# A change to a kernel

A Trainium2 kernel in raw Bass. Each change is traced through the code before it is run; then its result is given, and at the end why.

## The inputs

From the reference program:

~~~python
kernel_name = 'mk_vit_tower_d1_tok_img768_r4_a4e7ed'
~~~

The reference program's inputs, by name, type and shape:

~~~text
x: float32 [16, 3, 64, 64]
L0_tok_W0: float32 [64, 48]
L0_tok_b0: float32 [64]
L0_tok_W1: float32 [64, 192]
L0_tok_b1: float32 [64]
L0_tok_W2: float32 [64, 768]
L0_tok_b2: float32 [64]
L0_tok_Wf: float32 [192, 192]
L0_tok_bf: float32 [192]
L0_tok_idx0: int32 [4096]
L0_tok_idx1: int32 [1024]
L0_tok_idx2: int32 [256]
L0_attn_w_qkv: float32 [192, 576]
L0_attn_w_out: float32 [192, 192]
L0_attn_b_out: float32 [192]
L0_attn_ln_g: float32 [192]
L0_attn_ln_b: float32 [192]
L0_ffn_Wr: float32 [16, 192]
L0_ffn_W1: float32 [16, 192, 768]
L0_ffn_b1: float32 [16, 768]
L0_ffn_W2: float32 [16, 768, 192]
L0_ffn_b2: float32 [16, 192]
~~~

## The kernel

This version passes the check below. Parts that the changes do not touch are left out, as marked.

~~~python
import concourse.bass as bass
from concourse import mybir
from contextlib import ExitStack
def vit_tower(nc, x0, x1, x2, w0t, w1t, w2t, b012, wft, bf, idx0, idx1, idx2, w_qkv, w_out, b_out, ln_g, ln_b,
              wrt, ew1, eb1, ew2, eb2, c_ident, c_tri, c_interp1, c_interp2, c_iota, out):
    fp32, bf16, i32 = mybir.dt.float32, mybir.dt.bfloat16, mybir.dt.int32
    ALU, ACT, AX = mybir.AluOpType, mybir.ActivationFunctionType, mybir.AxisListType
    ds = bass.ds
    P = 128
    B, T, E = out.shape
    TT = T // P
    NT = B * TT
    GP = 16
    C0, C1, C2 = (a.shape[1] // B for a in (x0, x1, x2))
    T1, T2 = idx1.shape[0] // GP, idx2.shape[0] // GP
    EM = w0t.shape[1]
    KH = E // 2
    HD, HEADS = 16, E // 16
    U, HU = 4, HEADS // 4
    HH = HEADS // 2
    NPART = 3
# ... lines 22 to 28 stand in the diff
    PAIRS = TOPK * NT
    NTILE = PAIRS + NE - 1
    CG = 8
    EPS = 1e-5
    SCALE = 1.0 / HD ** 0.5
# ... lines 34 to 39 stand in the diff
    ctx = ExitStack()
    with ctx:
        def sb(name, shape, dt=fp32):
            return ctx.enter_context(nc.sbuf_tensor(name, shape, dt))
        def ps(name, shape):
# ... lines 45 to 47 left out
        ident = sb("ident", [P, P])
        ident16 = sb("ident16", [P, P], bf16)
        tri = sb("tri", [P, P])
        tri16 = sb("tri16", [P, P], bf16)
        ones16 = sb("ones16", [P, P], bf16)
# ... lines 53 to 68 stand in the diff
        bout_b = sb("bout_b", [P, E])
        lng_b = sb("lng_b", [P, E])
        lnb_b = sb("lnb_b", [P, E])
        i0 = sb("i0", [P, TT, GP], i32)
        i1 = sb("i1", [P, T1 * GP // P], i32)
        i2 = sb("i2", [P, T2 * GP // P], i32)
        n_shared, n_pixels = 17800, 5840
        shared = sb("shared", [P, n_shared])
        pixels = sb("pixels", [P, n_pixels])
        def carve(memory, size):
            at = [0]
            def part(shape, dt=fp32):
                n = 1
                for d in shape[1:]:
                    n *= d
                if dt == bf16:
                    n //= 2
                a = memory[0:shape[0], at[0]:at[0] + n]
                at[0] += n
                assert at[0] <= size
                if dt != fp32:
                    a = a.bitcast(dt)
                names = "abcd"[:len(shape) - 1]
                if len(shape) == 2:
                    return a
                return a.rearrange(f"p ({' '.join(names)}) -> p {' '.join(names)}",
                                   **dict(zip(names[1:], shape[2:])))
            return part
        early_pixels = carve(pixels, n_pixels)
        g2 = early_pixels([P, T2 * GP // P, B * C2])
# ... lines 99 to 110 stand in the diff
        rs1 = sb("rs1", [P, TT])
        var1 = sb("var1", [P, TT])
        xn1 = sb("xn1", [P, TT, E])
        x1T = sb("x1T", [KH, 2, T])
# ... lines 115 to 120 stand in the diff
        negmax = sb("negmax", [P, TT, HEADS])
        nmr = sb("nmr", [P, 2, TT, HH])
# ... lines 123 to 128 stand in the diff
        onT = sb("onT", [KH, 2 * T])
        yb = sb("yb", [P, TT, E])
        st2 = sb("st2", [P, TT, 6])
        mv2 = sb("mv2", [P, TT, 2])
        rs2 = sb("rs2", [P, TT])
        var2 = sb("var2", [P, TT])
        yn = sb("yn", [P, TT, E])
        yg = sb("yg", [P, TT, E])
        yl = sb("yl", [P, TT, E])
# ... lines 138 to 141 left out
        xrow = sb("xrow", [P, NT, E])
        x2T = sb("x2T", [KH, 2 * T])
        lg = sb("lg", [P, NT, NE])
        x2c = sb("x2c", [P, TT, E])
        padrow = sb("padrow", [P, E])
        tokid_i = sb("tokid_i", [P, NT], i32)
        padid_i = sb("padid_i", [P, NTILE], i32)
        late = carve(shared, n_shared)
        onehot = carve(pixels, n_pixels)
# ... lines 151 to 185 left out
        w2b = [late([P, FC, E]) for p in range(2)]
        b2b = [late([P, E]) for p in range(2)]
        NB = 4
        xt = [late([P, E]) for b in range(NB)]
# ... lines 190 to 195 left out
        ysum = [late([P, E]) for b in range(NB)]
        CT, NC = 4, NT // 4
        pair1 = carve(shared, n_shared)([P, NT, E])
        BK = ps("BK", [P, 8, 512])
        S, ST, M0, M1 = BK[:, 0:HU, :], BK[:, HU:2 * HU, :], BK[:, 6, :], BK[:, 7, :]
# ... lines 201 to 219 stand in the diff
            step(-1, 1, True, True, False, False, False)
            step(0, 0, True, True, True, False, False)
            step(1, 1, True, True, True, True, False)
            step(2, 0, True, True, True, True, True)
            with eng.Fori(1, B // 2 - 2) as k:
                step(2 * k + 1, 1, True, True, True, True, True)
                step(2 * k + 2, 0, True, True, True, True, True)
            step(B - 3, (B - 3) % 2, True, True, True, True, True)
            step(B - 2, (B - 2) % 2, False, True, True, True, True)
            step(B - 1, (B - 1) % 2, False, False, True, True, True)
            step(B, B % 2, False, False, False, True, True)
            step(B + 1, (B + 1) % 2, False, False, False, False, True)
        def apart(eng):
            eng.wait_ge(s["ld_const"], n_const)
        def more(n):
            return not isinstance(n, int) or n + 1 < B
        def half(i, p):
            return (i - p) // 2
        def wait_prev(eng, which, count):
            if not (isinstance(count, int) and count <= 0):
                eng.wait_ge(which, count)
        def tile_at(k, n):
            return k + n // 4, n % 4
        def moe_loads(sp):
            sp.wait_ge(s["r_tab"], 1)
            def expert(t):
                return sp.value_load(tab[0:1, ds(t, 1)], min_val=0, max_val=NE - 1)
            def fresh(t):
                if isinstance(t, int) and t < 2:
                    return None
                return sp.value_load(r_new[0:1, ds(t, 1)], min_val=0, max_val=1)
            def first(t, p):
                e, new = expert(t), fresh(t)
                wait_prev(sp, s["m_s1"], t - 1)
                sp.dma_start(w1b[p][0:KH, :, :], ew1[ds(e, 1), :, :].rearrange("a (c p) f -> p (a c) f", p=KH),
                             cond=new) \
                    .then_inc(s[f"m_wa{p}"], 16)
                sp.dma_start(w1b[p][KH:KH + 1, 1, :], eb1[ds(e, 1), :], cond=new).then_inc(s[f"m_wa{p}"], 16)
            def second(t, p):
                e, new = expert(t), fresh(t)
                wait_prev(sp, s["m_s2"], t - 1)
                sp.dma_start(w2b[p][:, :, :], ew2[ds(e, 1), :, :].rearrange("a (c p) d -> p (a c) d", p=P),
# ... lines 262 to 264 left out
                sp.dma_start(b2b[p][:, :], eb2[ds(e, 1), :].rearrange("a d -> (a d)").partition_broadcast(P),
# ... lines 266 to 278 left out
            for c in range(NC):
                at = slice(c * CT, (c + 1) * CT)
# ... lines 281 to 288 left out
        def moe_tensor(pe):
            pe.wait_ge(s["r_cnt"], 1)
            f = r_cnt[:, :, :].rearrange("p t e -> p (t e)")
            nc.tensor.matmul(M0, tri16[:, :], f, start=True, stop=True).then_inc(s["pe_rank"], 1)
            nc.tensor.matmul(M1, ones16[:, :], f, start=True, stop=True).then_inc(s["pe_tot"], 1)
# ... lines 294 to 356 left out
        def moe_vector(dve):
# ... lines 358 to 367 left out
            dve.wait_ge(s["dve_lg"], B)
# ... lines 369 to 384 left out
            V.tensor_tensor(r_cnt[:, :, :], r_hot[0][:, :, :], r_hot[1][:, :, :], ALU.add).then_inc(s["r_cnt"], 1)
# ... lines 386 to 420 left out
            for c in range(PAIRS // CG):
                b, at = c % 2, slice(c * CG, (c + 1) * CG)
# ... lines 423 to 453 left out
            def biased(q, r):
# ... lines 455 to 458 left out
                V.tensor_tensor(ysum[r][:, :], Y[p], b2b[p][:, :], ALU.add).then_inc(s["m_y"], 1)
# ... lines 460 to 470 left out
            for c in range(NC):
                dve.wait_ge(s[f"ld_p{c}"], 32)
                for k, rows in ((0, xrow), (1, pair1)):
                    for t in range(c * CT, (c + 1) * CT):
                        last = V.scalar_tensor_tensor(hr[:, t, :], rows[:, t, :], r_gate[k][:, t:t + 1], hr[:, t, :],
                                                      ALU.mult, ALU.add)
# ... lines 477 to 479 left out
        def moe_gpsimd(pool):
            tok = r_id[:, :, :].rearrange("p k t -> p (k t)")
            for c in range(PAIRS // CG):
# ... lines 483 to 485 left out
                nc.gpsimd.tensor_tensor(oh_v[c % 2][:, :, :], oh_hi[c % 2][:, :, :],
                                        tok[:, c * CG:(c + 1) * CG].unsqueeze(2).to_broadcast([P, CG, NTILE]),
                                        ALU.mult).then_inc(s["oh_id"], 1)
            pool.wait_ge(s["r_meta"], 2)
            pool.wait_ge(s["ld_pad"], 16)
            pool.wait_ge(s["st_x2"], 16)
            def rows(t):
# ... lines 493 to 501 left out
            for t in range(NB):
                rows(t)
            for t in range(NTILE):
                if t + NB < NTILE:
                    rows(t + NB)
                place(t)
        @block.sync
        def _(sp):
            sp.dma_start(i0[:, :, :], idx0.rearrange("(c p g) -> p c g", c=TT, g=GP)).then_inc(s["ld_idx0"], 16)
            sp.dma_start(i2[:, :], idx2.rearrange("(p c) -> p c", p=P)).then_inc(s["ld_idx2"], 16)
# ... lines 512 to 521 stand in the diff
                (bout_b[:, :], b_out.partition_broadcast(P)), (lng_b[:, :], ln_g.partition_broadcast(P)),
                (lnb_b[:, :], ln_b.partition_broadcast(P)),
# ... lines 524 to 532 stand in the diff
                sp.wait_ge(s["act_nmT"], 2 * i + v + 1)
                sp.dma_start(qs[p][KS:KM, v * HH:(v + 1) * HH, :], nmT[:, v, :]).then_inc(s[f"ld_mx{v}"], 16)
            def st_qk(n, p, which):
                apart(sp)
                sp.wait_ge(s["pool_k3" if which else "pool_q3"], n + 1)
                sp.dma_start(qk_d[p, which].rearrange("b (c r) t -> r b c t", r=KH), qk[:, which, :, :, :]) \
                    .then_inc(s[f"st_qk{p}"], 16)
            def ld_qk(p, m, which):
                sp.wait_ge(s[f"st_qk{p}"], 32 * m + 16 * which + 16)
                src = qk_d[p, which]
                if which:
                    for at, part in enumerate(KPART):
                        sp.dma_start(ks[p][at * HD:(at + 1) * HD, :, :],
                                     src[part].rearrange("(d h) t -> d h t", d=HD)).then_inc(s[f"ld_qk{p}"], 16)
                    return
                at = 0
                for nq in range(NPART, 0, -1):
# ... lines 550 to 559 stand in the diff
                    a_mx(i, p, 0)
                if tb:
                    m = half(n, q)
                    st_qk(n, q, 0)
                    ld_qk(q, m, 0)
                    st_qk(n, q, 1)
                if att:
# ... lines 567 to 576 stand in the diff
            sp.dma_start(g1_d.rearrange("(p c) n -> p c n", p=P), g1r[:, :, :]).then_inc(s["st_g1"], 16)
# ... lines 578 to 584 stand in the diff
            moe_loads(sp)
# ... lines 586 to 627 stand in the diff
                for c in range(2):
                    for t in range(TT):
                        last = transpose(M0[0:KH, (c * TT + t) * P:(c * TT + t + 1) * P],
                                         xn1[:, t, c * KH:(c + 1) * KH], P)
                last.then_inc(s["pe_x1T"], 1)
            def f_qk(n, which, free, done):
                pe.wait_ge(free, n + 1)
                for h in range(2):
                    at = which * E + h * KH
                    for c in range(2):
                        last = nc.tensor.matmul(M0[0:KH, h * T:(h + 1) * T], wqkv[:, c, at:at + KH], x1T[:, c, :],
                                                start=(c == 0), stop=(c == 1))
                last.then_inc(done, 1)
            def f_v(n):
                pe.wait_ge(s["dve_k"], n + 1)
                for t in range(TT):
                    for c in range(2):
                        last = nc.tensor.matmul(M0[:, t * E:(t + 1) * E], x1T[:, c, t * P:(t + 1) * P],
                                                wqkv[:, c, 2 * E:3 * E], start=(c == 0), stop=(c == 1))
                last.then_inc(s["pe_v"], 1)
            def a_s(i, p, u):
                if u == 0:
                    pe.wait_ge(s[f"ld_qk{p}"], N_QK * half(i, p) + N_QK)
                wait_prev(pe, s["dve_max"], U * i + u)
                for t in range(TT):
                    for a in range(HU):
                        h = HU * u + a
                        last = nc.tensor.matmul(S[:, a, t * T:(t + 1) * T], qs[p][0:KS, h, t * P:(t + 1) * P],
                                                ks[p][0:KS, h, :], start=True, stop=True)
                last.then_inc(s["pe_s"], 1)
            def a_nmT(i, v):
# ... lines 659 to 663 left out
                last.then_inc(s["pe_nmT"], 1)
            def a_st(i, p, u):
                if u % 2 == 0:
                    pe.wait_ge(s[f"ld_mx{u // 2}"], 16 * (i + 1))
                wait_prev(pe, s["act_exp"], U * i + u)
                for t in range(TT):
                    for a in range(HU):
                        h = HU * u + a
                        last = nc.tensor.matmul(ST[:, a, t * T:(t + 1) * T], ks[p][:, h, t * P:(t + 1) * P],
                                                qs[p][:, h, :], start=True, stop=True)
                last.then_inc(s["pe_st"], 1)
            def a_pv(i, p, u):
                if u == 0:
                    pe.wait_ge(s["act_v"], i + 1)
                pe.wait_ge(s["act_exp"], U * i + u + 1)
                for t in range(TT):
                    for a in range(HU):
                        last = nc.tensor.matmul(M1[32 * a:32 * a + 32, 0:T], v[p][:, t, HU * u + a, :],
                                                pT[u % 2][:, a, t * T:(t + 1) * T],
                                                start=(t == 0), stop=(t == TT - 1))
                last.then_inc(s["pe_pv"], 1)
            def b_oT(j, t):
                if t == 0:
                    pe.wait_ge(s["act_oT"], U * j + U)
# ... lines 688 to 691 left out
                last.then_inc(s["pe_oT"], 1)
            def b_onT(j):
# ... lines 694 to 699 left out
                last.then_inc(s["pe_onT"], 1)
            def b_y(j):
                pe.wait_ge(s["act_onT"], j + 1)
                for t in range(TT):
                    for c in range(2):
                        last = nc.tensor.matmul(M1[:, t * E:(t + 1) * E],
                                                onT[:, (c * TT + t) * P:(c * TT + t + 1) * P], wo[:, c, :],
                                                start=(c == 0), stop=(c == 1))
                last.then_inc(s["pe_yat"], 1)
            def b_x2T(j):
# ... lines 710 to 714 left out
                last.then_inc(s["pe_x2T"], 1)
            def b_lg(j):
# ... lines 717 to 722 left out
                last.then_inc(s["pe_lg"], 1)
            def step(i, p, ta, tb, att, clo, fin):
                n2, n, j, j2 = i + 2, i + 1, i - 1, i - 2
                if att:
                    a_s(i, p, 0)
                if clo:
                    pe.wait_ge(s["act_oT"], U * j + 3)
# ... lines 730 to 734 left out
                if att:
# ... lines 736 to 738 left out
                if tb:
                    f_qk(n, 0, s["act_x1T"], s["pe_q"])
                if att:
# ... lines 742 to 745 left out
                if tb:
                    f_qk(n, 1, s["dve_q"], s["pe_k"])
                if att:
                    a_s(i, p, 3)
                if clo:
                    if att:
                        pe.wait_ge(s["act_nmT"], 2 * i + 1)
                    b_onT(j)
                if att:
                    a_st(i, p, 0)
# ... lines 756 to 762 stand in the diff
                if att:
                    pe.wait_ge(s["dve_yb"], j + 1) if clo else pe.wait_ge(s["act_nmT"], 2 * i + 1)
                    a_nmT(i, 1)
                    a_st(i, p, 1)
                if ta:
# ... lines 768 to 784 stand in the diff
                    elif clo:
                        pe.wait_ge(s["dve_yb"], j + 1)
                    b_x2T(j2)
                if att:
                    a_st(i, p, 2)
                if ta:
                    f_h(n2)
                if fin:
                    b_lg(j2)
                if att:
# ... lines 795 to 821 stand in the diff
                nc.scalar.activation(x1T[:, :, :].rearrange("p c t -> p (c t)"), M0[0:KH, :], ACT.Copy) \
                    .then_inc(s["act_x1T"], 1)
            def f_qk(n, p, which, scale, ready, done):
                act.wait_ge(ready, n + 1)
                if which == 0:
                    wait_prev(act, s[f"st_qk{1 - p}"], 32 * half(n + 1, 1 - p))
                nc.scalar.activation(qk[:, which, 0, :, :].rearrange("p h t -> p (h t)"), M0[0:KH, :], ACT.Copy,
                                     scale=scale).then_inc(done, 1)
            def f_qk2(n, which, ready, done):
                act.wait_ge(ready, n + 1)
                nc.scalar.activation(qk[:, which, 1, :, :].rearrange("p h t -> p (h t)"), qkr[which][:, :], ACT.Copy) \
                    .then_inc(done, 1)
            def f_v(n, p):
                act.wait_ge(s["pe_v"], n + 1)
                wait_prev(act, s["pe_pv"], U * (n - 1))
                nc.scalar.activation(v[p][:, :, :, 0:HD],
                                     M0[:, 0:TT * E].rearrange("p (t h d) -> p t h d", t=TT, d=HD), ACT.Copy) \
                    .then_inc(s["act_v"], 1)
            def a_nmT(i, v):
                act.wait_ge(s["pe_nmT"], 2 * i + v + 1)
                nc.scalar.activation(nmT[:, v, :], M1[0:NPART * HH, 0:T], ACT.Copy).then_inc(s["act_nmT"], 1)
            def a_exp(i, u):
                act.wait_ge(s["pe_st"], U * i + u + 1)
                wait_prev(act, s["pe_pv"], U * i + u - 1)
                nc.scalar.activation(pT[u % 2][:, :, :], ST[:, :, :], ACT.Exp).then_inc(s["act_exp"], 1)
            def a_oT(i, u):
                act.wait_ge(s["pe_pv"], U * i + u + 1)
                if u == 0:
                    wait_prev(act, s["pe_oT"], TT * i)
                nc.scalar.activation(oT[:, u, :], M1[0:HU * 32, 0:T], ACT.Copy).then_inc(s["act_oT"], 1)
            def b_onT(j):
                act.wait_ge(s["pe_onT"], j + 1)
                wait_prev(act, s["pe_yat"], j)
                nc.scalar.activation(onT[:, :], M1[0:KH, :], ACT.Copy).then_inc(s["act_onT"], 1)
            def b_x2T(j):
                act.wait_ge(s["pe_x2T"], j + 1)
                wait_prev(act, s["pe_lg"], j)
                nc.scalar.activation(x2T[:, :], M1[0:KH, :], ACT.Copy).then_inc(s["act_x2T"], 1)
            def step(i, p, ta, tb, att, clo, fin):
                n2, n, j, j2 = i + 2, i + 1, i - 1, i - 2
                if clo:
                    a_oT(j, 3)
                if tb:
                    f_x1T(n)
                    f_qk(n, 1 - p, 0, SCALE, s["pe_q"], s["act_q"])
                if att:
                    a_nmT(i, 0)
                if tb:
                    f_qk2(n, 0, s["dve_q"], s["act_q2"])
                    f_qk(n, 1 - p, 1, 1.0, s["pe_k"], s["act_k"])
# ... lines 872 to 875 left out
                if att:
# ... lines 877 to 879 left out
                if att:
                    a_nmT(i, 1)
                    a_exp(i, 1)
                if ta:
# ... lines 884 to 918 stand in the diff
                last.then_inc(done_st, 1)
                apart(dve)
                dve.wait_ge(done_st, n + 1)
                for t in range(TT):
                    last = nc.vector.bn_aggr(mv[:, t, :], st[:, t, :])
                last.then_inc(done_mv, 1)
            def normalize(dst, src, mv, rs):
                for t in range(TT):
                    last = nc.vector.tensor_scalar(dst(t), src(t), mv[:, t, 0:1], rs[:, t:t + 1],
                                                   ALU.subtract, ALU.mult)
                return last
# ... lines 930 to 936 stand in the diff
                dve.wait_ge(s["dve_h"], n + 1)
                wait_prev(dve, s["pool_rs1"], n)
                norm_stats(lambda t: hr[:, ds(TT * n + t, 1), :].rearrange("p a e -> p (a e)"),
                           st1, mv1, s["dve_st1"], s["dve_mv1"], n)
            def f_x1(n):
                dve.wait_ge(s["pool_rs1"], n + 1)
                wait_prev(dve, s["pe_x1T"], n)
                normalize(lambda t: xn1[:, t, :], lambda t: hr[:, ds(TT * n + t, 1), :].rearrange("p a e -> p (a e)"),
                          mv1, rs1).then_inc(s["dve_x1"], 1)
            def f_qk(n, which, scale, ready, done):
                dve.wait_ge(ready, n + 1)
                nc.vector.scalar_tensor_tensor(qkr[which][:, :], M0[0:KH, :], scale,
                                               qk[:, which, 0, :, :].rearrange("p h t -> p (h t)"),
                                               ALU.mult, ALU.subtract).then_inc(done, 1)
            def a_max(i, u):
                dve.wait_ge(s["pe_s"], U * i + u + 1)
# ... lines 953 to 957 left out
            def b_on(j, t):
                dve.wait_ge(s["pe_oT"], TT * j + t + 1)
                if t == 0:
                    wait_prev(dve, s["pe_onT"], j)
# ... lines 962 to 964 left out
                nc.vector.tensor_tensor(on[:, t, :, :], m[:, :, 0:HD],
                                        rden[:, t, :].unsqueeze(2).to_broadcast([P, HEADS, HD]), ALU.mult) \
                    .then_inc(s["dve_on"], 1)
            def b_yb(j):
                dve.wait_ge(s["pe_yat"], j + 1)
                nc.vector.tensor_tensor(yb[:, :, :], M1[:, 0:TT * E].rearrange("p (t e) -> p t e", e=E),
                                        bout_b[:, :].unsqueeze(1).to_broadcast([P, TT, E]), ALU.add) \
# ... lines 972 to 976 left out
            def b_yn(j):
                dve.wait_ge(s["pool_rs2"], j + 1)
                wait_prev(dve, s["pool_h2"], j)
                normalize(lambda t: yn[:, t, :], lambda t: yb[:, t, :], mv2, rs2).then_inc(s["dve_yn"], 1)
            def b_stats(j):
                apart(dve)
                dve.wait_ge(s["pool_h2"], j + 1)
                wait_prev(dve, s["pool_rs3"], j)
                norm_stats(lambda t: hr[:, ds(TT * j + t, 1), :].rearrange("p a e -> p (a e)"),
                           st3, mv3, s["dve_st3"], s["dve_mv3"], j)
            def b_x2(j):
                dve.wait_ge(s["pool_rs3"], j + 1)
                wait_prev(dve, s["pool_r"], j)
                wait_prev(dve, s["pe_x2T"], j)
                normalize(lambda t: x2c[:, t, :], lambda t: hr[:, ds(TT * j + t, 1), :].rearrange("p a e -> p (a e)"),
                          mv3, rs3).then_inc(s["dve_x2"], 1)
            def b_lg(j):
                dve.wait_ge(s["pe_lg"], j + 1)
                nc.vector.tensor_copy(lg[:, ds(TT * j, TT), :], M1[:, 0:TT * NE].rearrange("p (t e) -> p t e", e=NE)) \
                    .then_inc(s["dve_lg"], 1)
            def step(i, p, ta, tb, att, clo, fin):
                n2, n, j, j2 = i + 2, i + 1, i - 1, i - 2
# ... lines 999 to 1006 left out
                if tb:
                    f_qk(n, 0, SCALE, s["act_q"], s["dve_q"])
                if att:
                    a_max(i, 2)
                if tb:
                    f_qk(n, 1, 1.0, s["act_k"], s["dve_k"])
                if att:
# ... lines 1014 to 1022 left out
                if ta:
                    f_h(n2)
                if fin:
                    b_lg(j2)
                if ta:
                    f_hst(n2)
                if clo:
                    b_stats(j)
                if ta:
                    f_x1(n2)
# ... lines 1033 to 1035 left out
        def _(pool):
            nc.gpsimd.memset(mhalf[:, :], -0.5)
            nc.gpsimd.memset(epsc[:, :], EPS)
            nc.gpsimd.memset(padrow[:, :], 0.0).then_inc(s["pool_init"], 1)
            pool.wait_ge(s["pool_init"], 1)
            nc.gpsimd.iota(padid_i[:, :], [[P, NTILE]], base=FIRST + NTOK + 1, channel_multiplier=1) \
                .then_inc(s["pool_init"], 1)
            nc.gpsimd.iota(tokid_i[:, :], [[1, NT]], base=1, channel_multiplier=NT).then_inc(s["pool_init"], 1)
            pool.wait_ge(s["ld_idx2"], 16)
            for c in range(T2 * GP // P):
                nc.gpsimd.indirect_dma_start(g2[:, c, :], None, x2,
                                             bass.IndirectOffsetOnAxis(i2[:, c:c + 1], 0)).then_inc(s["ga2"], 16)
            pool.wait_ge(s["ld_idx1"], 16)
            for c in range(T1 * GP // P):
                nc.gpsimd.indirect_dma_start(g1r[:, c, :], None, x1,
                                             bass.IndirectOffsetOnAxis(i1[:, c:c + 1], 0)).then_inc(s["ga1"], 16)
            pool.wait_ge(s["ld_idx0"], 16)
            for c in range(TT):
                for g in range(GP):
                    nc.gpsimd.indirect_dma_start(g0[:, c, g, :], None, x0,
                                                 bass.IndirectOffsetOnAxis(i0[:, c, g:g + 1], 0)) \
                        .then_inc(s["ga0"], 16)
            pool.wait_ge(s["ga0"], 16 * TT * GP)
            pool.wait_ge(s["ld_g1"], 16)
# ... lines 1060 to 1066 stand in the diff
            def rsqrt(rs, mv, var, ready, free, added, done, n):
                pool.wait_ge(ready, n + 1)
                wait_prev(pool, free, n)
                nc.gpsimd.tensor_tensor(var[:, :], mv[:, :, 1], epsc[:, :], ALU.add).then_inc(added, 1)
# ... lines 1071 to 1077 left out
            def a_nm(i, v):
                pool.wait_ge(s["dve_max"], U * i + 2 * v + 2)
                wait_prev(pool, s["pe_nmT"], 2 * i)
                m, rest, at = negmax[:, :, v * HH:(v + 1) * HH], nmr[:, v, :, :], NPART * (2 * i + v)
                one = ones[:, 0:TT * HH].rearrange("p (t h) -> p t h", t=TT)
                nc.gpsimd.tensor_tensor(nm[:, v, :, 0, :], m, one, ALU.mult).then_inc(s["pool_nmp"], 1)
                pool.wait_ge(s["pool_nmp"], at + 1)
                nc.gpsimd.tensor_tensor(rest, m, nm[:, v, :, 0, :], ALU.subtract).then_inc(s["pool_nmp"], 1)
                pool.wait_ge(s["pool_nmp"], at + 2)
                nc.gpsimd.tensor_tensor(nm[:, v, :, 1, :], rest, one, ALU.mult).then_inc(s["pool_nmp"], 1)
                pool.wait_ge(s["pool_nmp"], at + 3)
                nc.gpsimd.tensor_tensor(nm[:, v, :, 2, :], rest, nm[:, v, :, 1, :], ALU.subtract) \
                    .then_inc(s["pool_nm"], 1)
            def step(i, p, ta, tb, att, clo, fin):
                n2, n, j, j2 = i + 2, i + 1, i - 1, i - 2
                if att:
# ... lines 1094 to 1096 left out
                if att:
# ... lines 1098 to 1100 left out
                if clo:
                    hj = hr[:, ds(TT * j, TT), :]
                    rsqrt(rs2, mv2, var2, s["dve_mv2"], s["dve_yn"], s["pool_var2"], s["pool_rs2"], j)
                    pool.wait_ge(s["dve_yn"], j + 1)
                    nc.gpsimd.tensor_tensor(yg[:, :, :], yn[:, :, :], lng_b[:, :].unsqueeze(1).to_broadcast([P, TT, E]),
                                            ALU.mult).then_inc(s["pool_ln"], 1)
                    pool.wait_ge(s["pool_ln"], 2 * j + 1)
                    nc.gpsimd.tensor_tensor(yl[:, :, :], yg[:, :, :], lnb_b[:, :].unsqueeze(1).to_broadcast([P, TT, E]),
                                            ALU.add).then_inc(s["pool_ln"], 1)
                    pool.wait_ge(s["pool_ln"], 2 * j + 2)
                    nc.gpsimd.tensor_tensor(hj, hj, yl[:, :, :], ALU.add).then_inc(s["pool_h2"], 1)
                    apart(pool)
                    pool.wait_ge(s["pool_h2"], j + 1)
                if fin:
                    hj2 = hr[:, ds(TT * j2, TT), :]
                    pool.wait_ge(s["dve_x2"], j2 + 1)
                    nc.gpsimd.tensor_copy(xrow[:, ds(TT * j2, TT), :], x2c[:, :, :])
                    nc.gpsimd.tensor_tensor(hj2, hj2, x2c[:, :, :], ALU.add).then_inc(s["pool_r"], 1)
                if ta:
                    rsqrt(rs1, mv1, var1, s["dve_mv1"], s["dve_x1"], s["pool_var1"], s["pool_rs1"], n2)
# ... lines 1121 to 1138 left out
def kernel(**inputs):
# ... lines 1140 to 1145 left out
    B, C, H, _ = x.shape
    T, P = 256, 128
# ... lines 1148 to 1176 left out
~~~

## The check

Each version is built for the chip and then run in the instruction-level simulator with its race detector on. The run must end, and the outputs must be finite and agree with the reference within bounds. A version can fail by a data race, a semaphore race, a deadlock, NaN or inf, wrong values, a read of memory that it has not written, or a refusal by the build. The simulator fills memory that was never written with NaN and refuses most reads of bytes that still belong to an earlier tile.

## Change 1, to the kernel above

~~~diff
--- before.py
+++ after.py
@@ -22,7 +22,10 @@
     QPART, KPART = (0, 1, 2, 0, 1, 0), (0, 0, 0, 1, 1, 2)
     KS = len(QPART) * HD
     KM = KS + NPART
-    NX1, NX2 = GP * C1 // KH, GP * C2 // KH
+    X0, X1, X2 = GP * C0, GP * C1, GP * C2
+    NX1, NX2 = X1 // KH, X2 // P
+    G1, B2 = GP // NX1, P // T2
+    assert X0 + T2 + T1 == P
     NE, _, FF = ew1.shape
     FC = FF // P
     TOPK = 2
@@ -34,6 +37,7 @@
     x2_d = nc.dram_tensor("x2_rows", ((NT + 1) * P, E), fp32).ap()
     g1_d = nc.dram_tensor("level1_patches", (idx1.shape[0], x1.shape[1]), fp32).ap()
     g2_d = nc.dram_tensor("level2_patches", (idx2.shape[0], x2.shape[1]), fp32).ap()
+    o2_d = nc.dram_tensor("level2_rows", (B * T2, E), fp32).ap()
     qk_d = nc.dram_tensor("qk_parts", (2, 2, NPART, E, T), bf16).ap()
     NTOK, FIRST = NT * P, NT * P + P
     pair_d = nc.dram_tensor("pair_rows", (FIRST + NTOK + NTILE * P, E), fp32).ap()
@@ -53,16 +57,18 @@
         ones = sb("ones", [P, P])
         mhalf = sb("mhalf", [P, TT])
         epsc = sb("epsc", [P, TT])
-        bd = sb("bd", [P, P])
-        rr = sb("rr", [P, T])
-        bd2 = sb("bd2", [P, EM])
-        rr2 = sb("rr2", [P, T])
+        w0s = sb("w0s", [X0, EM])
         w1s = sb("w1s", [KH, NX1, EM])
-        w2s = sb("w2s", [KH, NX2, EM])
-        bias01 = sb("bias01", [P, 1])
-        bias2 = sb("bias2", [EM, 1])
-        wfa = sb("wfa", [P, E])
-        wfb = sb("wfb", [EM + 1, E])
+        w2s = sb("w2s", [P, NX2, EM])
+        wf = sb("wf", [EM, 3, E])
+        bcol = sb("bcol", [EM, 3])
+        brep = sb("brep", [EM, 3, P])
+        bf_b = sb("bf_b", [P, E])
+        wT = sb("wT", [EM, X2 + X1 + X0])
+        w1f = sb("w1f", [KH, NX1, E])
+        w0f = sb("w0f", [X0, E])
+        hbias = sb("hbias", [P, E])
+        hl = sb("hl", [P, T])
         wqkv = sb("wqkv", [KH, 2, 3 * E])
         wo = sb("wo", [KH, 2, E])
         wr = sb("wr", [KH, 2, NE])
@@ -99,12 +105,8 @@
         g1r = early_pixels([P, T1 * GP // P, B * C1])
         g0 = early_pixels([P, TT, GP, B * C0])
         g1 = carve(pixels, n_pixels)([T1, GP, B * C1])
+        hrow = carve(pixels, n_pixels)([P, B, E])
         xs0 = sb("xs0", [P, TT, GP, C0])
-        xs1 = sb("xs1", [T1, GP, C1])
-        xs2 = [sb(f"xs2{p}", [T2, GP, C2]) for p in range(2)]
-        x12T = sb("x12T", [KH, NX1 * T1 + NX2 * T2])
-        y01 = sb("y01", [P, T])
-        y2 = sb("y2", [EM + 1, T])
         hr = sb("hr", [P, NT, E])
         st1 = sb("st1", [P, TT, 6])
         mv1 = sb("mv1", [P, TT, 2])
@@ -115,6 +117,9 @@
         early = carve(shared, n_shared)
         qk = early([KH, 2, NPART, 2, T], bf16)
         qkr = [early([KH, 2 * T]) for which in range(2)]
+        x2r = early([P, B // B2, X2])
+        x2Ts = early([P, B // B2, NX2, P])
+        o2s = early([P, B // B2, E])
         qs = [early([KM, HEADS, T], bf16) for p in range(2)]
         ks = [early([KM, HEADS, T], bf16) for p in range(2)]
         v = [sb(f"v{p}", [P, TT, HEADS, 2 * HD]) for p in range(2)]
@@ -123,6 +128,8 @@
         nm = sb("nm", [P, 2, TT, NPART, HH], bf16)
         nmT = sb("nmT", [NPART * HH, 2, T], bf16)
         pT = [early([P, HU, 2 * T]) for p in range(2)]
+        x1Ts = early([KH, B, NX1, T1])
+        w2f = sb("w2f", [P, NX2, E])
         oT = sb("oT", [HU * 32, U, T])
         rden = sb("rden", [P, TT, HEADS])
         on = sb("on", [P, TT, HEADS, HD])
@@ -201,19 +208,19 @@
         H = [BK[:, 2 * p:2 * p + 2, :].rearrange("p b n -> p (b n)")[:, 0:FF] for p in range(2)]
         XT = [BK[:, 4 + p, :] for p in range(2)]
         Y = [BK[:, 6 + p, 0:E] for p in range(2)]
-        names = ("ld_const ld_idx0 ld_idx1 ld_idx2 ga0 ga1 ga2 ld_w dve_init pool_init ld_pad pool_xs "
-                 "pe_xT pe_o12 pe_y pe_h pe_x1T pe_q pe_k pe_v pe_s pe_nmT pe_st pe_pv "
-                 "pe_oT pe_onT pe_yat pe_x2T pe_lg act_xT act_o12 act_y act_x1T act_q act_k act_nmT act_exp "
+        names = ("ld_const ld_idx0 ld_idx1 ld_idx2 ga0 ga1 ga2 dve_init pool_init ld_pad pool_xs "
+                 "pe_xT pe_h pe_x1T pe_q pe_k pe_v pe_s pe_nmT pe_st pe_pv "
+                 "pe_oT pe_onT pe_yat pe_x2T pe_lg act_xT act_x1T act_q act_k act_nmT act_exp "
                  "act_oT act_onT act_x2T dve_max pool_nmp pool_nm dve_on dve_rden dve_h dve_st1 dve_mv1 dve_x1 dve_q dve_k pool_q3 pool_k3 act_q2 act_k2 act_v "
                  "dve_yb dve_st2 dve_mv2 dve_yn dve_st3 dve_mv3 dve_x2 dve_lg pool_rs1 pool_rs2 pool_rs3 "
-                 "ld_xs20 ld_xs21 st_g2 st_g1 ld_g1 st_qk0 st_qk1 ld_qk0 ld_qk1 ld_mx0 ld_mx1 pool_var1 pool_var2 pool_var3 pool_ln pool_h2 pool_r "
+                 "pe_wT act_wT pe_wf act_wf dve_wf dve_b pe_x2T_ act_x2T_ pe_o2 act_o2 st_o2 ld_x2 ld_o2 pe_x1T_ act_x1T_ pe_o1 act_o1 st_g2 st_g1 ld_g1 st_qk0 st_qk1 ld_qk0 ld_qk1 ld_mx0 ld_mx1 pool_var1 pool_var2 pool_var3 pool_ln pool_h2 pool_r "
                  "r_dve r_ls r_exp r_cnt pe_rank pe_tot r_id r_tab r_meta oh_hi oh_lo oh_id oh_pe st_x2 "
                  "m_x0 m_x1 m_x2 m_x3 m_wa0 m_wa1 m_wb0 m_wb1 m_b0 m_b1 m_tr m_xT m_s1 m_gelu m_s2 m_y "
                  "m_sc0 m_sc1 m_sc2 m_sc3 ld_p0 ld_p1 ld_p2 ld_p3 ld_p4 ld_p5 ld_p6 ld_p7 c_first c_out "
                  "out_done").split()
         s = {n: sem(n) for n in names}
         N_QK = 16 * (NPART + len(KPART))
-        n_const = 16 * 16
+        n_const = 16 * 19
         block = ctx.enter_context(nc.Block())
         def over_images(eng, step):
             step(-2, 0, True, False, False, False, False)
@@ -512,10 +519,13 @@
             sp.dma_start(i1[:, :], idx1.rearrange("(p c) -> p c", p=P)).then_inc(s["ld_idx1"], 16)
             consts = [
                 (ident[:, :], c_ident), (tri[:, :], c_tri), (iota[:, :], c_iota),
+                (w0s[:, :], w0t),
                 (w1s[:, :, :], w1t.rearrange("(c p) e -> p c e", p=KH)),
-                (w2s[:, :, :], w2t.rearrange("(c p) e -> p c e", p=KH)),
-                (bias01[:, :], b012[0:P, :]), (bias2[:, :], b012[P:P + EM, :]),
-                (wfa[:, :], wft[0:P, :]), (wfb[0:EM, :], wft[P:E, :]), (wfb[EM:EM + 1, :], bf),
+                (w2s[:, :, :], w2t.rearrange("(c p) e -> p c e", p=P)),
+                (bcol[:, :], b012.rearrange("(l e) a -> e (l a)", l=3)),
+                (wf[:, :, :], wft.rearrange("(l e) n -> e l n", l=3)),
+                (bf_b[:, :], bf.rearrange("a n -> (a n)").partition_broadcast(P)),
+                (hl[X0:X0 + T2, :], c_interp2), (hl[X0 + T2:P, :], c_interp1),
                 (wqkv[:, :, :], w_qkv.rearrange("(c p) n -> p c n", p=KH)),
                 (wo[:, :, :], w_out.rearrange("(c p) n -> p c n", p=KH)),
                 (wr[:, :, :], wrt.rearrange("(c p) n -> p c n", p=KH)),
@@ -524,9 +534,6 @@
             ]
             for dst, src in consts:
                 sp.dma_start(dst, src).then_inc(s["ld_const"], 16)
-            sp.wait_ge(s["dve_init"], 1)
-            for dst, src in ((bd[0:GP * C0, 0:EM], w0t), (rr[P - T1:P, :], c_interp1), (rr2[0:T2, :], c_interp2)):
-                sp.dma_start(dst, src).then_inc(s["ld_w"], 16)
             sp.wait_ge(s["pool_init"], 3)
             sp.dma_start(x2_d[NT * P:NT * P + P, :], padrow[:, :]).then_inc(s["ld_pad"], 16)
             def a_mx(i, p, v):
@@ -550,10 +557,6 @@
                     sp.dma_start(qs[p][at * HD:(at + nq) * HD, :, :],
                                  src[0:nq].rearrange("b (d h) t -> b d h t", d=HD)).then_inc(s[f"ld_qk{p}"], 16)
                     at += nq
-            def f_xs2(n, p):
-                wait_prev(sp, s["pe_xT"], n - 1)
-                sp.dma_start(xs2[p][:, :, :], g2_d.rearrange("(t g) (b c) -> b t g c", g=GP, c=C2)[ds(n, 1)]
-                             .rearrange("a t g c -> (a t) g c")).then_inc(s[f"ld_xs2{p}"], 16)
             def step(i, p, ta, tb, att, clo, fin):
                 n, q = i + 1, 1 - p
                 if att:
@@ -567,10 +570,6 @@
                     a_mx(i, p, 1)
                 if tb:
                     ld_qk(q, m, 1)
-                if att:
-                    sp.wait_ge(s["pe_st"], U * i + U)
-                if ta and more(i + 2):
-                    f_xs2(i + 3, q)
             sp.wait_ge(s["ga2"], 16 * (T2 * GP // P))
             sp.dma_start(g2_d.rearrange("(p c) n -> p c n", p=P), g2[:, :, :]).then_inc(s["st_g2"], 16)
             sp.wait_ge(s["ga1"], 16 * (T1 * GP // P))
@@ -578,7 +577,16 @@
             sp.wait_ge(s["st_g2"], 16)
             sp.wait_ge(s["st_g1"], 16)
             sp.dma_start(g1[:, :, :], g1_d.rearrange("(t g) n -> t g n", g=GP)).then_inc(s["ld_g1"], 16)
-            f_xs2(0, 0)
+            rows = g2_d.rearrange("(t g) (b c) -> b t g c", g=GP, c=C2)
+            for b in range(B):
+                at = b % B2 * T2
+                sp.dma_start(x2r[at:at + T2, b // B2, :].rearrange("t (g c) -> t g c", c=C2), rows[b]) \
+                    .then_inc(s["ld_x2"], 16)
+            sp.wait_ge(s["act_o2"], 1)
+            sp.dma_start(o2_d.rearrange("(k q) e -> q k e", q=P), o2s[:, :, :]).then_inc(s["st_o2"], 16)
+            sp.wait_ge(s["st_o2"], 16)
+            sp.wait_ge(s["pe_x1T_"], 1)
+            sp.dma_start(hrow[X0:X0 + T2, :, :], o2_d.rearrange("(b t) e -> t b e", t=T2)).then_inc(s["ld_o2"], 16)
             over_images(sp, step)
             sp.wait_ge(s["pool_r"], B)
             sp.dma_start(x2_d[0:NT * P, :].rearrange("(p t) e -> p t e", t=NT), xrow[:, :, :]).then_inc(s["st_x2"], 16)
@@ -586,42 +594,71 @@
         @block.tensor
         def _(pe):
             pe.wait_ge(s["ld_const"], n_const)
-            pe.wait_ge(s["ld_w"], 48)
             pe.wait_ge(s["dve_init"], 3)
             def transpose(dst, src, n):
                 return nc.tensor.matmul(dst, src, ident[0:n, 0:n], start=True, stop=True, is_transpose=True)
-            def f_xT(n, p):
+            def fold():
+                flat = BK[:, 0:2, :].rearrange("p b n -> p (b n)")
+                for c in range(NX2):
+                    transpose(flat[0:EM, c * P:(c + 1) * P], w2s[:, c, :], P)
+                for c in range(NX1):
+                    transpose(flat[0:EM, X2 + c * KH:X2 + (c + 1) * KH], w1s[:, c, :], KH)
+                transpose(flat[0:EM, X2 + X1:X2 + X1 + X0], w0s[:, :], X0).then_inc(s["pe_wT"], 1)
+                pe.wait_ge(s["act_wT"], 1)
+                for c in range(NX2):
+                    nc.tensor.matmul(BK[:, 2 + c // 2, c % 2 * E:(c % 2 + 1) * E], wT[:, c * P:(c + 1) * P], wf[:, 2, :],
+                                     start=True, stop=True)
+                for c in range(NX1):
+                    at = X2 + c * KH
+                    nc.tensor.matmul(BK[0:KH, 5, c * E:(c + 1) * E], wT[:, at:at + KH], wf[:, 1, :], start=True, stop=True)
+                nc.tensor.matmul(BK[0:X0, 6, 0:E], wT[:, X2 + X1:X2 + X1 + X0], wf[:, 0, :], start=True, stop=True)
+                pe.wait_ge(s["dve_b"], 1)
+                for l in range(3):
+                    last = nc.tensor.matmul(BK[:, 6, E:2 * E], brep[:, l, :], wf[:, l, :], start=(l == 0), stop=(l == 2))
+                last.then_inc(s["pe_wf"], 1)
+            def level2():
+                pe.wait_ge(s["ld_x2"], 16 * B)
+                for k in range(B // B2):
+                    for c in range(NX2):
+                        at = k * NX2 + c
+                        last = transpose(BK[:, at // 4, at % 4 * P:(at % 4 + 1) * P], x2r[:, k, c * P:(c + 1) * P], P)
+                last.then_inc(s["pe_x2T_"], 1)
+                pe.wait_ge(s["act_x2T_"], 1)
+                pe.wait_ge(s["act_wf"], 1)
+                pe.wait_ge(s["dve_wf"], 1)
+                for k in range(B // B2):
+                    for c in range(NX2):
+                        last = nc.tensor.matmul(BK[:, 7, k * E:(k + 1) * E], x2Ts[:, k, c, :], w2f[:, c, :],
+                                                start=(c == 0), stop=(c == NX2 - 1))
+                last.then_inc(s["pe_o2"], 1)
+            def level1():
+                pe.wait_ge(s["ld_g1"], 16)
+                for b in range(B):
+                    for c in range(NX1):
+                        at = b * NX1 + c
+                        last = transpose(BK[0:KH, at // 8, at % 8 * T1:(at % 8 + 1) * T1],
+                                         g1[:, c * G1:(c + 1) * G1, b * C1:(b + 1) * C1], T1)
+                last.then_inc(s["pe_x1T_"], 1)
+                pe.wait_ge(s["act_x1T_"], 1)
+                pe.wait_ge(s["act_o2"], 1)
+                for b in range(B):
+                    for c in range(NX1):
+                        last = nc.tensor.matmul(BK[P - T1:P, b // 2, b % 2 * E:(b % 2 + 1) * E], x1Ts[:, b, c, :],
+                                                w1f[:, c, :], start=(c == 0), stop=(c == NX1 - 1))
+                    if b % 2:
+                        last.then_inc(s["pe_o1"], 1)
+                pe.wait_ge(s["act_o1"], B // 2)
+                pe.wait_ge(s["dve_wf"], 2)
+                pe.wait_ge(s["ld_o2"], 16)
+            def f_xT(n):
                 for c in range(TT):
-                    transpose(M0[0:GP * C0, c * P:(c + 1) * P], xs0[:, c, :, :].rearrange("p g c -> p (g c)"), P)
-                f = xs1[:, :, :].rearrange("p g c -> p (g c)")
-                for c in range(NX1):
-                    transpose(M0[0:KH, T + c * T1:T + (c + 1) * T1], f[:, c * KH:(c + 1) * KH], T1)
-                f = xs2[p][:, :, :].rearrange("p g c -> p (g c)")
-                at = T + NX1 * T1
-                for c in range(NX2):
-                    last = transpose(M0[0:KH, at + c * T2:at + (c + 1) * T2], f[:, c * KH:(c + 1) * KH], T2)
+                    last = transpose(M0[0:X0, c * P:(c + 1) * P], xs0[:, c, :, :].rearrange("p g c -> p (g c)"), P)
                 last.then_inc(s["pe_xT"], 1)
-            def f_o12(n):
+            def f_h(n):
                 pe.wait_ge(s["act_xT"], n + 1)
-                for c in range(NX1):
-                    nc.tensor.matmul(M0[P - T1:P, 0:EM], x12T[:, c * T1:(c + 1) * T1], w1s[:, c, :],
-                                     start=(c == 0), stop=(c == NX1 - 1))
-                at = NX1 * T1
-                for c in range(NX2):
-                    last = nc.tensor.matmul(M0[0:T2, EM:2 * EM], x12T[:, at + c * T2:at + (c + 1) * T2],
-                                            w2s[:, c, :], start=(c == 0), stop=(c == NX2 - 1))
-                last.then_inc(s["pe_o12"], 1)
-            def f_y(n):
-                pe.wait_ge(s["act_o12"], n + 1)
-                nc.tensor.matmul(M0[:, 0:T], bd[:, :], rr[:, :], start=True, stop=True)
-                nc.tensor.matmul(M0[0:EM, T:2 * T], bd2[:, :], rr2[:, :], start=True, stop=True) \
-                    .then_inc(s["pe_y"], 1)
-            def f_h(n):
-                pe.wait_ge(s["act_y"], n + 1)
                 for c in range(TT):
-                    o = M0[:, c * E:(c + 1) * E]
-                    nc.tensor.matmul(o, y01[:, c * P:(c + 1) * P], wfa[:, :], start=True, stop=False)
-                    last = nc.tensor.matmul(o, y2[:, c * P:(c + 1) * P], wfb[:, :], start=False, stop=True)
+                    last = nc.tensor.matmul(M0[:, c * E:(c + 1) * E], hl[:, c * P:(c + 1) * P],
+                                            hrow[:, ds(n, 1), :].rearrange("p a e -> p (a e)"), start=True, stop=True)
                 last.then_inc(s["pe_h"], 1)
             def f_x1T(n):
                 pe.wait_ge(s["dve_x1"], n + 1)
@@ -756,7 +793,6 @@
                 if clo:
                     b_y(j)
                 if ta:
-                    pe.wait_ge(s[f"ld_xs2{p}"], 16 * half(n2, p) + 16)
                     pe.wait_ge(s["pool_xs"], n2 + 1)
                 if tb:
                     f_v(n)
@@ -768,17 +804,13 @@
                     if tb:
                         apart(pe)
                         pe.wait_ge(s["act_v"], n + 1)
-                    f_xT(n2, p)
+                    f_xT(n2)
                 if att:
                     pe.wait_ge(s["act_nmT"], 2 * i + 2)
                     a_pv(i, p, 0)
-                if ta:
-                    f_o12(n2)
                 if att:
                     pe.wait_ge(s["act_oT"], U * i + 1)
                     a_pv(i, p, 1)
-                if ta:
-                    f_y(n2)
                 if fin:
                     if att:
                         pe.wait_ge(s["act_oT"], U * i + 2)
@@ -795,27 +827,41 @@
                     a_st(i, p, 3)
                     pe.wait_ge(s["dve_lg"], j2 + 1) if fin else pe.wait_ge(s["act_oT"], U * i + 2)
                     a_pv(i, p, 2)
+            fold()
+            level2()
+            level1()
             over_images(pe, step)
             moe_tensor(pe)
         @block.scalar
         def _(act):
             act.wait_ge(s["ld_const"], n_const)
+            def copies():
+                act.wait_ge(s["pe_wT"], 1)
+                nc.scalar.activation(wT[:, :], BK[0:EM, 0:2, :].rearrange("p b n -> p (b n)")[:, 0:X2 + X1 + X0],
+                                     ACT.Copy).then_inc(s["act_wT"], 1)
+                act.wait_ge(s["pe_wf"], 1)
+                nc.scalar.activation(w2f[:, :, :].rearrange("p (b c) e -> p b c e", c=2),
+                                     BK[:, 2:5, 0:2 * E].rearrange("p b (c e) -> p b c e", e=E), ACT.Copy)
+                nc.scalar.activation(w1f[:, :, :], BK[0:KH, 5, 0:2 * E].rearrange("p (c e) -> p c e", e=E), ACT.Copy) \
+                    .then_inc(s["act_wf"], 1)
+                act.wait_ge(s["pe_x2T_"], 1)
+                nc.scalar.activation(x2Ts[:, :, :, :].rearrange("p k c t -> p (k c t)"),
+                                     BK[:, 0:3, :].rearrange("p b n -> p (b n)"), ACT.Copy).then_inc(s["act_x2T_"], 1)
+                act.wait_ge(s["pe_o2"], 1)
+                nc.scalar.activation(o2s[:, :, :], BK[:, 7, 0:2 * E].rearrange("p (k e) -> p k e", e=E), ACT.Copy) \
+                    .then_inc(s["act_o2"], 1)
+                act.wait_ge(s["pe_x1T_"], 1)
+                nc.scalar.activation(x1Ts[:, :, :, :].rearrange("p b c t -> p (b c t)"),
+                                     BK[0:KH, 0:4, :].rearrange("p b n -> p (b n)"), ACT.Copy).then_inc(s["act_x1T_"], 1)
+                for b in range(B // 2):
+                    act.wait_ge(s["pe_o1"], b + 1)
+                    nc.scalar.activation(hrow[P - T1:P, 2 * b:2 * b + 2, :],
+                                         BK[P - T1:P, b, 0:2 * E].rearrange("p (k e) -> p k e", e=E), ACT.Copy) \
+                        .then_inc(s["act_o1"], 1)
             def f_xT(n):
                 act.wait_ge(s["pe_xT"], n + 1)
-                wait_prev(act, s["pe_y"], n)
-                nc.scalar.activation(rr[0:GP * C0, :], M0[0:GP * C0, 0:T], ACT.Copy)
-                nc.scalar.activation(x12T[:, :], M0[0:KH, T:2 * T], ACT.Copy).then_inc(s["act_xT"], 1)
-            def f_o12(n):
-                act.wait_ge(s["pe_o12"], n + 1)
-                nc.scalar.activation(bd[P - T1:P, EM:2 * EM], M0[P - T1:P, 0:EM], ACT.Copy)
-                nc.scalar.activation(bd2[0:T2, :], M0[0:T2, EM:2 * EM], ACT.Copy) \
-                    .then_inc(s["act_o12"], 1)
-            def f_y(n):
-                act.wait_ge(s["pe_y"], n + 1)
                 wait_prev(act, s["pe_h"], n)
-                nc.scalar.activation(y01[:, :], M0[:, 0:T], ACT.Identity, bias=bias01[:, :])
-                nc.scalar.activation(y2[0:EM, :], M0[0:EM, T:2 * T], ACT.Identity, bias=bias2[:, :]) \
-                    .then_inc(s["act_y"], 1)
+                nc.scalar.activation(hl[0:X0, :], M0[0:X0, 0:T], ACT.Copy).then_inc(s["act_xT"], 1)
             def f_x1T(n):
                 act.wait_ge(s["pe_x1T"], n + 1)
                 wait_prev(act, s["pe_v"], n)
@@ -884,35 +930,38 @@
                     f_xT(n2)
                 if att:
                     a_oT(i, 0)
-                if ta:
-                    f_o12(n2)
                 if att:
                     a_oT(i, 1)
-                if ta:
-                    f_y(n2)
                 if fin:
                     b_x2T(j2)
                 if att:
                     a_exp(i, 2)
                     a_exp(i, 3)
                     a_oT(i, 2)
+            copies()
             over_images(act, step)
             moe_scalar(act)
         @block.vector
         def _(dve):
-            for a in (bd, rr, bd2):
-                nc.vector.memset(a[:, :], 0.0)
-            nc.vector.memset(rr2[:, :], 0.0).then_inc(s["dve_init"], 1)
+            nc.vector.memset(ones[:, :], 1.0).then_inc(s["dve_init"], 1)
             for p in range(2):
                 nc.vector.memset(v[p][:, :, :, :], 1.0)
                 nc.vector.memset(ks[p][KS:KM, :, :], 1.0)
-            nc.vector.memset(ones[:, :], 1.0)
-            nc.vector.memset(y2[EM:EM + 1, :], 1.0).then_inc(s["dve_init"], 1)
+            nc.vector.memset(ones16[:, :], 1.0).then_inc(s["dve_init"], 1)
             dve.wait_ge(s["dve_init"], 2)
             dve.wait_ge(s["ld_const"], n_const)
-            nc.vector.memset(ones16[:, :], 1.0)
+            for l in range(3):
+                last = nc.vector.tensor_scalar(brep[:, l, :], ones[0:EM, :], bcol[:, l:l + 1], None, ALU.mult)
+            last.then_inc(s["dve_b"], 1)
             nc.vector.tensor_copy(tri16[:, :], tri[:, :])
             nc.vector.tensor_copy(ident16[:, :], ident[:, :]).then_inc(s["dve_init"], 1)
+            dve.wait_ge(s["pe_wf"], 1)
+            nc.vector.tensor_tensor(hbias[:, :], BK[:, 6, E:2 * E], bf_b[:, :], ALU.add)
+            nc.vector.tensor_copy(w0f[:, :], BK[0:X0, 6, 0:E]).then_inc(s["dve_wf"], 1)
+            dve.wait_ge(s["dve_wf"], 1)
+            dve.wait_ge(s["pe_x1T_"], 1)
+            nc.vector.tensor_copy(hrow[0:X0, :, :], w0f[:, :].unsqueeze(1).to_broadcast([X0, B, E])) \
+                .then_inc(s["dve_wf"], 1)
             def norm_stats(src, st, mv, done_st, done_mv, n):
                 for t in range(TT):
                     last = nc.vector.bn_stats(st[:, t, :], src(t))
@@ -930,7 +979,8 @@
             def f_h(n):
                 dve.wait_ge(s["pe_h"], n + 1)
                 dst = hr[:, ds(TT * n, TT), :]
-                nc.vector.tensor_copy(dst, M0[:, 0:TT * E].rearrange("p (t e) -> p t e", e=E)) \
+                nc.vector.tensor_tensor(dst, M0[:, 0:TT * E].rearrange("p (t e) -> p t e", e=E),
+                                        hbias[:, :].unsqueeze(1).to_broadcast([P, TT, E]), ALU.add) \
                     .then_inc(s["dve_h"], 1)
             def f_hst(n):
                 apart(dve)
@@ -1060,7 +1110,6 @@
             pool.wait_ge(s["dve_init"], 3)
             def f_xs(n):
                 wait_prev(pool, s["pe_xT"], n)
-                nc.gpsimd.tensor_copy(xs1[:, :, :], g1[:, :, ds(n * C1, C1)])
                 nc.gpsimd.tensor_copy(xs0[:, :, :, :].rearrange("p t g c -> p (t g) c"),
                                       g0[:, :, :, ds(n * C0, C0)].rearrange("p t g c -> p (t g) c")) \
                     .then_inc(s["pool_xs"], 1)
~~~

### Trace

1. The diff, hunk by hunk.
 - Constants: `X0, X1, X2`, `NX2` over P, `G1`, `B2`, and an assert.
 - DRAM: `o2_d`.
 - SBUF: `bd, rr, bd2, rr2, bias01, bias2, wfa, wfb` give way to `w0s, wf, bcol, brep, bf_b, wT, w1f, w0f, hbias, hl`; `xs1, xs2, x12T, y01, y2` go; `hrow` is carved in `pixels`; `x2r, x2Ts, o2s, x1Ts` in `shared`; `w2f` is a separate tensor.
 - Semaphores: `ld_w`, `pe_y`, `ld_xs2*` and others go, about twenty come; `n_const` goes from `16 * 16` to `16 * 19`.
 - Sync: a new `consts` list, the `ld_w` loads and `f_xs2` removed, `x2r`, `o2_d` and `hrow` moves added.
 - Tensor: `fold`, `level2`, `level1` ahead of the loop; `f_xT` and `f_h` reduced; `f_o12`, `f_y` removed.
 - Scalar: `copies()`, shorter `f_xT`.
 - Vector: changed memsets, `brep`, `hbias`, `w0f`, `hrow` writes, an add in `f_h`.
 - Pool: the `xs1` copy goes.

2. Shapes. `T` is 256 and `P` 128. The copy of `BK[:, 2:5, 0:2 * E]` into `w2f` needs NX2 = 6, so X2 = 768 and C2 = 48. `x2Ts` takes 3 banks, 1536 columns, so B // B2 = 2. The values E = 192, KH = 96, EM = 64, C1 = 12, C0 = 3, T1 = 64, T2 = 16, B = 16 fit every line: X0 + T2 + T1 = 48 + 16 + 64 = 128, NX1 = 2, B2 = 8, G1 = 8. The assert holds.

3. Do the carves fit? For `shared`, in fp32 words: qk 1536, qkr 1024, x2r 1536, x2Ts 1536, o2s 384, qs 3072, ks 3072, pT 3072, x1Ts 2048. The sum is 17280, within 17800. In `pixels`, `hrow` is 16 * 192 = 3072 words, within 5840. It lies over `g2`, `g1r` and `g1`, and ends where `g0` starts (1536 + 1536 = 3072), so `g0` survives. Separate tensors grow by about 4787 - 4098 = 689 words, 2.7 KiB. The full SBUF total cannot be formed, because lines 151 to 185 and others are left out.

4. PSUM placement in `fold`. `flat` covers banks 0 and 1; columns run to 768 + 192 + 48 = 1008, and no 128-, 96- or 48-column piece crosses 512 (bank 0 holds c = 0 to 3). The products go to banks 2 to 4 (two of 192 columns each), bank 5, and bank 6 at 0:192 and 192:384. In bank 6 the first group is closed before the second opens, so the clearing of written bits over the bank costs no partial sum; the Trainium skill's PSUM page says only bits are cleared, not data. Fine.

5. Who may start? `fold` on the tensor engine is preceded by `pe.wait_ge(s["ld_const"], n_const)`. The scalar block begins with the same wait, and the vector block has `dve.wait_ge(s["ld_const"], n_const)` after its memsets. Does the new list supply `n_const`? The value is `16 * 19` = 304.

6. Increments of `ld_const` come from `for dst, src in consts: sp.dma_start(dst, src).then_inc(s["ld_const"], 16)`, one per list entry. The old entries: ident, tri, iota (3); w1s, w2s (5); bias01, bias2 (7); wfa and two pieces of wfb (10); wqkv, wo, wr (13); bout_b, lng_b, lnb_b (16). That is 16 entries and matches `16 * 16` exactly, so the printed list is the whole supply in the passing version.

7. The new entries: ident, tri, iota (3); w0s (4); w1s (5); w2s (6); bcol (7); wf (8); bf_b (9); `hl[X0:X0 + T2, :]` and `hl[X0 + T2:P, :]` (11); wqkv, wo, wr (14); bout_b, lng_b, lnb_b (17). That is 17 entries, and 17 * 16 = 272.

8. Could two entries hide in lines not printed? The old line numbers settle it: the hunk covers 512 to 521, ending at wr; 522 is the bout_b/lng_b line and 523 the lnb_b line; 524 to 532 are the nine old lines of the next hunk's span, which starts with the closing bracket and the `for`. No list line is left out. Could another instruction increment `ld_const`? The removed loads used `ld_w`, not `ld_const`, and no changed line elsewhere increments it. Any unchanged unseen increment would have put the old total above its 256. The semaphore therefore stops at 272, and 304 never arrives.

9. Following the stall. Vector runs its memsets, raising `dve_init` to 2, then waits for 304. Tensor and scalar stop at their first line. Pool does its gathers and stops no later than `pool.wait_ge(s["dve_init"], 3)`, since the third increment follows the vector wait. Sync loads `g1`, then `x2r`, both after `st_g2`, then stops at `sp.wait_ge(s["act_o2"], 1)`, which scalar cannot post. All five queues are held.

10. Does anything fail before the stall? Sync writes `g1` over `g2` and `g1r` only after the waits on `st_g2` and `st_g1` at 16. `x2r` reads `g2_d` after `st_g2` as well, and the vector memsets reach `ks`, `v`, `ones`, `ones16`, which do not overlap `x2r`. No race appears in the part that runs.

11. Build legality of the new operands. `bcol` comes from `b012.rearrange("(l e) a -> e (l a)", l=3)`, a strided load of 4-byte pieces with a trailing dim of size 1. How the rearrange merges `l` with that size-1 dim is not shown, so a refusal is possible though not indicated. `hl` loads start at partitions 48 and 64 by DMA. Matmul outputs at `BK[P - T1:P, ...]` start at partition 64, an allowed column position. Each two-input vector op has one PSUM tensor at most: `hbias` reads `BK` and `bf_b`; `f_h` reads `M0` and `hbias`. No operand is plainly illegal.

12. Remaining orders, had the start been reached. `hrow[0:X0]` is written after `pe_x1T_`, when the tensor engine has read `g1`; the `o2_d` load waits for `pe_x1T_` too; the scalar writes of `hrow[P - T1:P]` follow `pe_o1`, a later increment on the same in-order tensor queue. `level1` ends with `act_o1`, `dve_wf` at 2 and `ld_o2`, so `f_h` reads a complete `hrow`. Bank reuse in `level1` waits on `act_x1T_`. These close.

13. Weighing. The wait for 304 against a supply of 272 is certain on every schedule and holds the first instruction of two engines. The alternatives, an overfull SBUF or a refused `bcol` pattern, rest on lines not shown and come behind it. The forecast is a hang: tensor, scalar and vector wait for `ld_const` for ever, and pool and sync wait on them.

Verdict before the run: it deadlocks (chance of passing: 4 in 100).

### Result

The version was refused by the build.

~~~text
ValueError: Your last dimension for b012 ap.ap=[[1, 64], [64, 3]] isn't contiguous! This results in O(n) DMAs for 1 element each. Fix or silence with `dma_start(..., allow_slow_non_contiguous=True)` or `with nc.allow_non_contiguous_dma(reason=...)`, which add [1, 1] padding
  line 1223, in kernel: vit_tower(nc, *args)
  line 515, in vit_tower: @block.sync
  line 536, in _: sp.dma_start(dst, src).then_inc(s["ld_const"], 16)
~~~

## Trying a fix

The message refuses the `bcol` load: `b012.rearrange("(l e) a -> e (l a)", l=3)` makes the source [[1, 64], [64, 3]], so the last dimension steps 64 elements between its three values. Step 11 only suspected this line. The change set it off, since the old bias loads took plain row slices. A repair can fill the same [EM, 3] tile from contiguous slices, one load per level, without the override the message offers. That makes 17 - 1 + 3 = 19 entries, exactly `16 * 19`, which also cures the shortfall of steps 7 and 8. One more printed fault is mended: `level2` transposes into bank 2 (`at` 8 to 11) before its `act_wf` wait, while scalar may still read `BK[:, 2:5, 0:2 * E]` into `w2f`; the wait moves ahead of those writes.

~~~diff
--- before.py
+++ after.py
@@ -523,5 +523,5 @@
                 (w1s[:, :, :], w1t.rearrange("(c p) e -> p c e", p=KH)),
                 (w2s[:, :, :], w2t.rearrange("(c p) e -> p c e", p=P)),
-                (bcol[:, :], b012.rearrange("(l e) a -> e (l a)", l=3)),
+                *[(bcol[:, l:l + 1], b012[l * EM:(l + 1) * EM, :]) for l in range(3)],
                 (wf[:, :, :], wft.rearrange("(l e) n -> e l n", l=3)),
                 (bf_b[:, :], bf.rearrange("a n -> (a n)").partition_broadcast(P)),
@@ -619,4 +619,5 @@
             def level2():
                 pe.wait_ge(s["ld_x2"], 16 * B)
+                pe.wait_ge(s["act_wf"], 1)
                 for k in range(B // B2):
                     for c in range(NX2):
@@ -625,5 +626,4 @@
                 last.then_inc(s["pe_x2T_"], 1)
                 pe.wait_ge(s["act_x2T_"], 1)
-                pe.wait_ge(s["act_wf"], 1)
                 pe.wait_ge(s["dve_wf"], 1)
                 for k in range(B // B2):
~~~

Each new source is a [64, 1] row slice like the old `b012[P:P + EM, :]`, which the build took. The 19 loads supply all 304 counts, so the queues start. The moved wait closes no cycle, because `act_wf` depends only on `pe_wf`, posted by `fold`. The remaining risks are a refusal of the strided `g1` operand in the `level1` transposes, and an order that rests on left-out lines. The buffers were allocated before the failing line, so space is likely sound. A pass is more likely than not. Chance of passing: 77 in 100.

The patched version was refused by the build.

~~~text
AssertionError: matmul: the stationary operand (lhsT) lowers to [[5840, 64], [192, 8], [1, 12]], which must be a [K, M] pattern with exactly one free dimension (got 3 dims including the partition dim); slice or rearrange lhsT so its free dims merge (the compiler back end: "RHS AP can only have one free dimension")
  line 594, in vit_tower: @block.tensor
  line 832, in _: level1()
  line 639, in level1: last = transpose(BK[0:KH, at // 8, at % 8 * T1:(at % 8 + 1) * T1],
  line 599, in transpose: return nc.tensor.matmul(dst, src, ident[0:n, 0:n], start=True, stop=True, is_transpose=True)
~~~

### A second try, on top of the first

The first fault is gone: the build now passes the sync block's loads, and another refusal that it hid shows at `level1()`; the moved wait is not yet run. The message gives `lhsT` as [[5840, 64], [192, 8], [1, 12]]. `g1` is [T1, GP, B * C1], so one image's slice holds C1 = 12 adjacent values, and the next of G1 = 8 groups starts B * C1 = 192 later. These dims cannot merge. The change set it off by transposing straight from `g1`, without the packed `xs1`. A repair can lay each image's X1 = 192 values together. Filling `g1` as [T1, B, X1] with one load per image, as `x2r` is filled, does so in the same 3072 words with no copy. Both waits on `ld_g1`, tensor's and pool's, then need the full 16 * B.

~~~diff
--- before.py
+++ after.py
@@ -105,5 +105,5 @@
         g1r = early_pixels([P, T1 * GP // P, B * C1])
         g0 = early_pixels([P, TT, GP, B * C0])
-        g1 = carve(pixels, n_pixels)([T1, GP, B * C1])
+        g1 = carve(pixels, n_pixels)([T1, B, X1])
         hrow = carve(pixels, n_pixels)([P, B, E])
         xs0 = sb("xs0", [P, TT, GP, C0])
@@ -577,5 +577,7 @@
             sp.wait_ge(s["st_g2"], 16)
             sp.wait_ge(s["st_g1"], 16)
-            sp.dma_start(g1[:, :, :], g1_d.rearrange("(t g) n -> t g n", g=GP)).then_inc(s["ld_g1"], 16)
+            rows1 = g1_d.rearrange("(t g) (b c) -> b t g c", g=GP, c=C1)
+            for b in range(B):
+                sp.dma_start(g1[:, b, :].rearrange("t (g c) -> t g c", c=C1), rows1[b]).then_inc(s["ld_g1"], 16)
             rows = g2_d.rearrange("(t g) (b c) -> b t g c", g=GP, c=C2)
             for b in range(B):
@@ -633,10 +635,10 @@
                 last.then_inc(s["pe_o2"], 1)
             def level1():
-                pe.wait_ge(s["ld_g1"], 16)
+                pe.wait_ge(s["ld_g1"], 16 * B)
                 for b in range(B):
                     for c in range(NX1):
                         at = b * NX1 + c
                         last = transpose(BK[0:KH, at // 8, at % 8 * T1:(at % 8 + 1) * T1],
-                                         g1[:, c * G1:(c + 1) * G1, b * C1:(b + 1) * C1], T1)
+                                         g1[:, b, c * KH:(c + 1) * KH], T1)
                 last.then_inc(s["pe_x1T_"], 1)
                 pe.wait_ge(s["act_x1T_"], 1)
@@ -1107,5 +1109,5 @@
                         .then_inc(s["ga0"], 16)
             pool.wait_ge(s["ga0"], 16 * TT * GP)
-            pool.wait_ge(s["ld_g1"], 16)
+            pool.wait_ge(s["ld_g1"], 16 * B)
             pool.wait_ge(s["dve_init"], 3)
             def f_xs(n):
~~~

Each transpose now reads KH = 96 adjacent words per partition, in the group-then-channel order that `w1s` expects. The loads have the form of the `x2r` loads, which the build took, and end at 256 on `ld_g1`, which both waiters ask for. They still follow `st_g2` and `st_g1`, so the overlap with `g2` and `g1r` is safe. The loop and the run itself are untested, so a hidden race or another refusal remains possible, though the printed orders close. Chance of passing: 77 in 100.

The patched version passed the check.

The run confirms that the contiguous `bcol` and `g1` loads build and that 304 counts arrive; it does not prove the moved `act_wf` wait needed, and nothing was run on a chip. The patch cures both refusals. It gives up the overlap of the `level2` transposes with the `w2f` and `w1f` copies. "Both waits" is too strong: printed pool code no longer reads `g1`, so its wait could likely go. `G1` is left unused.

## Why change 1 failed

The rule that decides the first refusal is the builder's: in a raw Bass kernel like this one, a DMA's last dimension must not be strided, unless the kernel gives one of the overrides that the message names. The Trainium skill's DMA page gives the reason: a strided last dimension lowers to one descriptor per element. Before the change the bias loads took row slices of `b012`, which has one column, and so met the rule. The three slices meet it too, though each partition still receives single values, so the transfers likely stay as small. For `bcol` the patch thus satisfies the check without making the moved pieces larger.

The second refusal has its own rule: outside the DoubleRow modes, the free dimensions of a matmul's stationary operand must merge into exactly one. Before the change the pool engine's copy into `xs1` packed an image's values first, and the transposes read that tile flattened.

With 16 loads on `ld_g1`, a count of 16 would no longer mean that any one load has landed in full. The DMA page says that DMAs in flight on one semaphore fill each other's counts, so a reader of `g1` has to wait for all of them.

The build refuses the version with change 1 alone, so no program exists and nothing reaches a chip.

The trace in hindsight. Step 11 went wrong. It called the `bcol` refusal "possible though not indicated" without working out the strides. It also ended with "No operand is plainly illegal", having never tested the `g1` slice in `level1`, which the second run refused. Step 12 took that read as given.

Step 13 ranked a hang above a refusal, although a refused build leaves nothing to hang. It also said that a refused `bcol` pattern rests on lines not shown; the removed entry `(bias01[:, :], b012[0:P, :])`, which fills a `[P, 1]` tensor, already shows that `b012` has one column.

Steps 6 to 9 counted correctly, and the stall they found is a real fault, though one that only a built program could meet. The patched version lacks it.

Step 12 closed too early on the banks as well: it checked reuse in `level1` but not in `level2`, whose transposes reach bank 2. A race was likely there behind the refusals and the stall; no version was run that would show it.

To carry over. When a change adds a DMA with a rearranged source or a matmul on a sliced tile, write out the step and count pairs and check them against the operand's rule (for a DMA a contiguous last dimension or an explicit override, for a stationary operand free dimensions that merge into one) before tracing waits that only a built program can reach.
